# Raw-engine DLRM tower: embedding gathers, packed split-precision pair interactions and a three-layer MLP in four super-tile turns

A Trainium2 kernel in raw Bass, reviewed for correctness before it was run.

## The reference

~~~python
import numpy as np
import jax
import jax.numpy as jnp
def _softmax(x, axis=-1):
    return jax.nn.softmax(x, axis=axis)
def _gelu(x):
    return jax.nn.gelu(x, approximate=True)
def _silu(x):
    return jax.nn.silu(x)
def _sigmoid(x):
    return jax.nn.sigmoid(x)
def _layernorm(x, axis=-1, eps=1e-05):
    m = jnp.mean(x, axis=axis, keepdims=True)
    v = jnp.var(x, axis=axis, keepdims=True)
    return (x - m) / jnp.sqrt(v + eps)
def _scatter_add(tgt, idx, src, axis=0):
    return tgt.at[idx].add(src)
def _segment_sum(src, seg, n):
    return jax.ops.segment_sum(src, seg, n)
kernel_name = 'mk_dlrm_tower_d1_rec_r8_1a6e3d'
def setup_inputs(seed: int=0):
    np.random.seed(seed)
    _w = jnp.asarray
    def _rec_inputs():
        import jax
        import jax.numpy as jnp
        _tk = jax.random.key(seed)
        ids = jnp.stack([jax.random.randint(jax.random.fold_in(_tk, 200 + f), (2048,), 0, v, jnp.int32) for f, v in enumerate([1250, 1250, 1000, 1000, 1000, 1000, 1250, 125000, 12500, 1000, 1250, 12500, 1000, 1250, 12500, 1250, 12500, 1000, 12500, 12500, 12500, 1000, 1250, 1250, 1000, 1000])], axis=1)
        tbl_0 = 0.05 * jax.random.normal(jax.random.fold_in(_tk, 500 + 0), (1250, 128), jnp.float32)
        tbl_1 = 0.05 * jax.random.normal(jax.random.fold_in(_tk, 500 + 1), (1250, 128), jnp.float32)
        tbl_2 = 0.05 * jax.random.normal(jax.random.fold_in(_tk, 500 + 2), (1000, 128), jnp.float32)
        tbl_3 = 0.05 * jax.random.normal(jax.random.fold_in(_tk, 500 + 3), (1000, 128), jnp.float32)
        tbl_4 = 0.05 * jax.random.normal(jax.random.fold_in(_tk, 500 + 4), (1000, 128), jnp.float32)
        tbl_5 = 0.05 * jax.random.normal(jax.random.fold_in(_tk, 500 + 5), (1000, 128), jnp.float32)
        tbl_6 = 0.05 * jax.random.normal(jax.random.fold_in(_tk, 500 + 6), (1250, 128), jnp.float32)
        tbl_7 = 0.05 * jax.random.normal(jax.random.fold_in(_tk, 500 + 7), (125000, 128), jnp.float32)
        tbl_8 = 0.05 * jax.random.normal(jax.random.fold_in(_tk, 500 + 8), (12500, 128), jnp.float32)
        tbl_9 = 0.05 * jax.random.normal(jax.random.fold_in(_tk, 500 + 9), (1000, 128), jnp.float32)
        tbl_10 = 0.05 * jax.random.normal(jax.random.fold_in(_tk, 500 + 10), (1250, 128), jnp.float32)
        tbl_11 = 0.05 * jax.random.normal(jax.random.fold_in(_tk, 500 + 11), (12500, 128), jnp.float32)
        tbl_12 = 0.05 * jax.random.normal(jax.random.fold_in(_tk, 500 + 12), (1000, 128), jnp.float32)
        tbl_13 = 0.05 * jax.random.normal(jax.random.fold_in(_tk, 500 + 13), (1250, 128), jnp.float32)
        tbl_14 = 0.05 * jax.random.normal(jax.random.fold_in(_tk, 500 + 14), (12500, 128), jnp.float32)
        tbl_15 = 0.05 * jax.random.normal(jax.random.fold_in(_tk, 500 + 15), (1250, 128), jnp.float32)
        tbl_16 = 0.05 * jax.random.normal(jax.random.fold_in(_tk, 500 + 16), (12500, 128), jnp.float32)
        tbl_17 = 0.05 * jax.random.normal(jax.random.fold_in(_tk, 500 + 17), (1000, 128), jnp.float32)
        tbl_18 = 0.05 * jax.random.normal(jax.random.fold_in(_tk, 500 + 18), (12500, 128), jnp.float32)
        tbl_19 = 0.05 * jax.random.normal(jax.random.fold_in(_tk, 500 + 19), (12500, 128), jnp.float32)
        tbl_20 = 0.05 * jax.random.normal(jax.random.fold_in(_tk, 500 + 20), (12500, 128), jnp.float32)
        tbl_21 = 0.05 * jax.random.normal(jax.random.fold_in(_tk, 500 + 21), (1000, 128), jnp.float32)
        tbl_22 = 0.05 * jax.random.normal(jax.random.fold_in(_tk, 500 + 22), (1250, 128), jnp.float32)
        tbl_23 = 0.05 * jax.random.normal(jax.random.fold_in(_tk, 500 + 23), (1250, 128), jnp.float32)
        tbl_24 = 0.05 * jax.random.normal(jax.random.fold_in(_tk, 500 + 24), (1000, 128), jnp.float32)
        tbl_25 = 0.05 * jax.random.normal(jax.random.fold_in(_tk, 500 + 25), (1000, 128), jnp.float32)
        _rk = jax.random.fold_in(_tk, 7)
        r_dense_x = -0.000514642 + 1.00011 * jax.random.normal(jax.random.fold_in(_rk, 101), (2048, 128), jnp.float32)
        W_top1 = 0.0456912 * jax.random.normal(jax.random.fold_in(_tk, 801), (479, 512), jnp.float32)
        W_top2 = 0.0441942 * jax.random.normal(jax.random.fold_in(_tk, 802), (512, 256), jnp.float32)
        W_top3 = 0.0625 * jax.random.normal(jax.random.fold_in(_tk, 803), (256, 1), jnp.float32)
        b_top1 = jnp.zeros((512,), jnp.float32)
        b_top2 = jnp.zeros((256,), jnp.float32)
        return (r_dense_x, ids, tbl_0, tbl_1, tbl_2, tbl_3, tbl_4, tbl_5, tbl_6, tbl_7, tbl_8, tbl_9, tbl_10, tbl_11, tbl_12, tbl_13, tbl_14, tbl_15, tbl_16, tbl_17, tbl_18, tbl_19, tbl_20, tbl_21, tbl_22, tbl_23, tbl_24, tbl_25, W_top1, b_top1, W_top2, b_top2, W_top3)
    r_dense_x, ids, tbl_0, tbl_1, tbl_2, tbl_3, tbl_4, tbl_5, tbl_6, tbl_7, tbl_8, tbl_9, tbl_10, tbl_11, tbl_12, tbl_13, tbl_14, tbl_15, tbl_16, tbl_17, tbl_18, tbl_19, tbl_20, tbl_21, tbl_22, tbl_23, tbl_24, tbl_25, W_top1, b_top1, W_top2, b_top2, W_top3 = _rec_inputs()
    def _L0_rec_setup():
        import jax, jax.numpy as jnp
        import numpy as np
        F = 26
        D = 128
        B = 2048
        _TRIU_I, _TRIU_J = np.triu_indices(F + 1, k=1)
        _TRIU_I = jnp.asarray(_TRIU_I)
        _TRIU_J = jnp.asarray(_TRIU_J)
        key = jax.random.key(seed)
        k1, k2 = jax.random.split(key)
        sparse_x = jax.random.normal(k1, (B, F, D), dtype=jnp.float32)
        dense_x = jax.random.normal(k2, (B, D), dtype=jnp.float32)
        return {'sparse_x': sparse_x, 'dense_x': dense_x}
    _L0_rec_all = _L0_rec_setup()
    _L0_rec_in = {k: v for k, v in _L0_rec_all.items() if k in ()}
    del _L0_rec_all
    return {'r_dense_x': r_dense_x, 'ids': ids, 'tbl_0': tbl_0, 'tbl_1': tbl_1, 'tbl_2': tbl_2, 'tbl_3': tbl_3, 'tbl_4': tbl_4, 'tbl_5': tbl_5, 'tbl_6': tbl_6, 'tbl_7': tbl_7, 'tbl_8': tbl_8, 'tbl_9': tbl_9, 'tbl_10': tbl_10, 'tbl_11': tbl_11, 'tbl_12': tbl_12, 'tbl_13': tbl_13, 'tbl_14': tbl_14, 'tbl_15': tbl_15, 'tbl_16': tbl_16, 'tbl_17': tbl_17, 'tbl_18': tbl_18, 'tbl_19': tbl_19, 'tbl_20': tbl_20, 'tbl_21': tbl_21, 'tbl_22': tbl_22, 'tbl_23': tbl_23, 'tbl_24': tbl_24, 'tbl_25': tbl_25, 'W_top1': W_top1, 'b_top1': b_top1, 'W_top2': W_top2, 'b_top2': b_top2, 'W_top3': W_top3}
def reference(r_dense_x, ids, tbl_0, tbl_1, tbl_2, tbl_3, tbl_4, tbl_5, tbl_6, tbl_7, tbl_8, tbl_9, tbl_10, tbl_11, tbl_12, tbl_13, tbl_14, tbl_15, tbl_16, tbl_17, tbl_18, tbl_19, tbl_20, tbl_21, tbl_22, tbl_23, tbl_24, tbl_25, W_top1, b_top1, W_top2, b_top2, W_top3):
    import jax
    import jax.numpy as jnp
    def _L0_rec_ref(sparse_x, dense_x):
        import jax, jax.numpy as jnp
        import numpy as np
        F = 26
        D = 128
        B = 2048
        _TRIU_I, _TRIU_J = np.triu_indices(F + 1, k=1)
        _TRIU_I = jnp.asarray(_TRIU_I)
        _TRIU_J = jnp.asarray(_TRIU_J)
        combined = jnp.concatenate([sparse_x, dense_x[:, None, :]], axis=1)
        interact = jnp.einsum('bfd,bgd->bfg', combined, combined)
        return interact[:, _TRIU_I, _TRIU_J]
    e = jnp.stack([tbl_0[ids[:, 0]], tbl_1[ids[:, 1]], tbl_2[ids[:, 2]], tbl_3[ids[:, 3]], tbl_4[ids[:, 4]], tbl_5[ids[:, 5]], tbl_6[ids[:, 6]], tbl_7[ids[:, 7]], tbl_8[ids[:, 8]], tbl_9[ids[:, 9]], tbl_10[ids[:, 10]], tbl_11[ids[:, 11]], tbl_12[ids[:, 12]], tbl_13[ids[:, 13]], tbl_14[ids[:, 14]], tbl_15[ids[:, 15]], tbl_16[ids[:, 16]], tbl_17[ids[:, 17]], tbl_18[ids[:, 18]], tbl_19[ids[:, 19]], tbl_20[ids[:, 20]], tbl_21[ids[:, 21]], tbl_22[ids[:, 22]], tbl_23[ids[:, 23]], tbl_24[ids[:, 24]], tbl_25[ids[:, 25]]], axis=1)
    z = _L0_rec_ref(e, r_dense_x)
    z = z.reshape(z.shape[0], -1)
    h = jnp.concatenate([z, r_dense_x], axis=1)
    h = jnp.maximum(h @ W_top1 + b_top1, 0.0)
    h = jnp.maximum(h @ W_top2 + b_top2, 0.0)
    y = h @ W_top3
    return y
_drawn_inputs = setup_inputs
def setup_inputs(seed=0):
    import zlib
    import numpy as np
    out = dict(_drawn_inputs(seed))
    spreads = {'b_top1': (0.0, 0.1), 'b_top2': (0.0, 0.1)}
    factors = {}
    for name, (base, spread) in spreads.items():
        noise = np.random.default_rng([zlib.crc32(name.encode()), seed]).standard_normal(out[name].shape)
        drawn = base * np.exp(spread * noise) if base else spread * noise
        out[name] = jnp.asarray(drawn.astype(out[name].dtype))
    for name, factor in factors.items():
        out[name] = (out[name] * factor).astype(out[name].dtype)
    return out
~~~

## The kernel

A first version; none has passed the check yet.

The kernel computes the whole tower for 2048 samples in four turns of 512. Pool gathers 26 embedding rows per sample, TensorE transposes them, and one float32r matmul pair computes four samples' 27×27 products. Each fp32 value is split into a rounded high part and a remainder: the Gram stage keeps `half·half + half·low`, and adding its transpose restores the symmetric product at half scale, which doubled first-layer weights undo. Three dense layers follow on transposed activations, and hand-written semaphores connect five engine streams.

~~~python
import concourse.bass as bass
from concourse import mybir
from contextlib import ExitStack
def dlrm_tower_kernel(nc, x, ids, tables, w1, b1, w2, b2, w3, out):
    fp32 = mybir.dt.float32
    f32r = mybir.dt.float32r
    i32 = mybir.dt.int32
    u32 = mybir.dt.uint32
    ALU = mybir.AluOpType
    ACT = mybir.ActivationFunctionType
    B, D = x.shape
    NT = len(tables)
    F = NT + 1
    TILE = 128
    SUPER = 4
    TURNS = B // (TILE * SUPER)
    AHEAD = 2
    UNIT = 2
    UNITS = SUPER // UNIT
    COLS = TILE * SUPER
    FP = 32
    FM = 28
    S = 4
    GT = TILE // S
    GB = 4
    BANK = 512
    BATCH = 2 * GB
    BATCHES = UNIT * GT // BATCH
    PAIRS = F * (F - 1) // 2
    ZC = 3
    ZR = PAIRS // ZC
    H1 = w1.shape[1]
    H2 = w2.shape[1]
    N1 = H1 // 128
    N2 = H2 // 128
    GROUPS = [(g, min(4, F - g)) for g in range(0, F, 4)]
    NG = len(GROUPS)
    MB = [(j, min(4, F - j)) for j in range(0, F, 4)]
    ctx = ExitStack()
    with ctx:
        def sb(name, shape, dt):
            return ctx.enter_context(nc.sbuf_tensor(name, shape, dt))
        def sem(name):
            return ctx.enter_context(nc.semaphore(name))
        idx = sb("idx", [128, AHEAD, NT], i32)
        emb = sb("emb", [128, AHEAD, F, D], fp32)
        ident = sb("ident", [128, 128], fp32)
        half = sb("half", [128, UNIT * TILE, FP], f32r)
        low = sb("low", [128, UNIT * TILE, FP], f32r)
        den_h = sb("den_h", [128, S, TILE], f32r)
        den_l = sb("den_l", [128, S, TILE], f32r)
        gram = sb("gram", [128, SUPER * GT, FM], fp32)
        full = sb("full", [128, F, S, FP], fp32)
        tri = sb("tri", [128, S, PAIRS], fp32)
        z_h = sb("z_h", [ZR, ZC, COLS], f32r)
        z_l = sb("z_l", [ZR, ZC, COLS], f32r)
        h1_x = sb("h1_x", [128, 2, COLS], fp32)
        h1_h = sb("h1_h", [128, N1, COLS], f32r)
        h1_l = sb("h1_l", [128, N1, COLS], f32r)
        h2 = sb("h2", [128, N2, COLS], fp32)
        y = sb("y", [1, 2, COLS], fp32)
        w_raw = full[:].rearrange("p j s f -> p (j s f)")
        w1z_raw = w_raw[:ZR, 0:ZC * H1].rearrange("p (c n) -> p c n", c=ZC)
        w1d_raw = w_raw[:, ZC * H1:(ZC + 1) * H1]
        w2_raw = w_raw[:, (ZC + 1) * H1:(ZC + 1) * H1 + N1 * H2].rearrange("p (c n) -> p c n", c=N1)
        w1z_h = sb("w1z_h", [ZR, ZC, H1], f32r)
        w1z_l = sb("w1z_l", [ZR, ZC, H1], f32r)
        w1d_h = sb("w1d_h", [128, H1], f32r)
        w1d_l = sb("w1d_l", [128, H1], f32r)
        w2_h = sb("w2_h", [128, N1, H2], f32r)
        w2_l = sb("w2_l", [128, N1, H2], f32r)
        w3_sb = sb("w3_sb", [128, N2], fp32)
        b1_sb = sb("b1_sb", [128, N1], fp32)
        b2_sb = sb("b2_sb", [128, N2], fp32)
        ps_in = ctx.enter_context(nc.psum_tensor("ps_in", [128, 2, BANK], fp32))
        ps_gr = ctx.enter_context(nc.psum_tensor("ps_gr", [128, 2, 2, BANK], fp32))
        ps_mx = ctx.enter_context(nc.psum_tensor("ps_mx", [128, 2, BANK], fp32))
        ids_in = [sem(f"ids_in{t}") for t in range(AHEAD)]
        dense_in = [sem(f"dense_in{t}") for t in range(AHEAD)]
        rows_in = [[sem(f"rows_in{t}_{g}") for g in range(NG)] for t in range(AHEAD)]
        emb_free = [sem(f"emb_free{t}") for t in range(AHEAD)]
        tile_begun = sem("tile_begun")
        weights_in = sem("weights_in")
        small_in = sem("small_in")
        zeroed = sem("zeroed")
        ident_zeroed = sem("ident_zeroed")
        ident_made = sem("ident_made")
        w_high = sem("w_high")
        w_split = sem("w_split")
        turned = sem("turned")
        half_made = sem("half_made")
        low_made = sem("low_made")
        gram_done = sem("gram_done")
        gram_act = sem("gram_act")
        gram_dve = sem("gram_dve")
        mid_done = sem("mid_done")
        mid_out = sem("mid_out")
        tri_made = sem("tri_made")
        z_done = sem("z_done")
        z_high = sem("z_high")
        z_low = sem("z_low")
        l1_done = sem("l1_done")
        h1_high = sem("h1_high")
        h1_full = sem("h1_full")
        h1_low = sem("h1_low")
        l2_done = sem("l2_done")
        h2_made = sem("h2_made")
        l3_done = sem("l3_done")
        y_made = sem("y_made")
        y_out = sem("y_out")
        block = ctx.enter_context(nc.Block())
        NB = SUPER * NG
        NGB = UNITS * BATCHES
        NMB = len(MB)
        SLOTS = 2
        MIX_ORDER = [("mid", k) for k in range(NMB)] + [("z", k) for k in range(ZC)] + \
                    [("l1", k) for k in range(N1)] + [("l2", k) for k in range(N2)] + [("l3", 0)]
        NMIX = len(MIX_ORDER)
        mix_slot = {what: n % SLOTS for n, what in enumerate(MIX_ORDER)}
        if NMIX % SLOTS:
            last_slot = mix_slot[("l3", 0)]
            assert last_slot == 0
        def gathered(w):
            first, n = GROUPS[w]
            return sum(f < NT for f in range(first, first + n))
        def own_block(k, s):
            src = ps_gr[s * FP:(s + 1) * FP, k % SLOTS, :, 0:GB * S * FM] \
                .rearrange("p b (g s j) -> p b g s j", g=GB, s=S)[:, :, :, s, :]
            dst = gram[s * FP:(s + 1) * FP, k * BATCH:(k + 1) * BATCH, :] \
                .rearrange("p (b g) j -> p b g j", b=2)
            return dst, src
        @block.sync
        def _(sp):
            sp.dma_start(w3_sb[:], w3[:, :]).then_inc(small_in, 16)
            sp.dma_start(b1_sb[:], b1[:, :]).then_inc(small_in, 16)
            sp.dma_start(b2_sb[:], b2[:, :]).then_inc(small_in, 16)
            with sp.Fori(0, TURNS) as i:
                for t in range(SUPER):
                    slot, turn = t % AHEAD, i * (SUPER // AHEAD) + t // AHEAD
                    sp.wait_ge(emb_free[slot], turn)
                    at = (i * SUPER + t) * TILE
                    sp.dma_start(idx[:, slot, :], ids[bass.ds(at, TILE), :]).then_inc(ids_in[slot], 16)
                    sp.dma_start(emb[:, slot, NT, :], x[bass.ds(at, TILE), :]).then_inc(dense_in[slot], 16)
                sp.wait_ge(y_made, i + 1)
                sp.dma_start(out[0:1, bass.ds(i * COLS, COLS)], y[0:1, 0, :]).then_inc(y_out, 16)
            sp.wait_ge(y_out, 16 * TURNS)
        @block.gpsimd
        def _(pool):
            pool.wait_ge(ident_zeroed, 1)
            nc.gpsimd.affine_select(out=ident[:], in_=ident[:], compare_op=ALU.not_equal, fill=1.0, base=0,
                                    pattern=[[-1, 128]], channel_multiplier=1).then_inc(ident_made, 1)
            with pool.Fori(0, TURNS) as i:
                for t in range(SUPER):
                    slot, turn = t % AHEAD, i * (SUPER // AHEAD) + t // AHEAD
                    pool.wait_ge(ids_in[slot], 16 * (turn + 1))
                    pool.wait_ge(emb_free[slot], turn)
                    pool.sem_inc(tile_begun, 1)
                    for f in range(NT):
                        pool.indirect_dma_start(
                            emb[:, slot, f, :], None, tables[f],
                            bass.IndirectOffsetOnAxis(ap=idx[:, slot, f:f + 1].bitcast(u32), axis=0),
                        ).then_inc(rows_in[slot][f // 4], 16)
        @block.tensor
        def _(pe):
            pe.wait_ge(ident_made, 1)
            pe.wait_ge(zeroed, 1)
            pe.wait_ge(small_in, 48)
            pe.wait_ge(w_split, 3)
            with pe.Fori(0, TURNS) as i:
                for u in range(UNITS):
                    for h in range(UNIT):
                        t = u * UNIT + h
                        slot, turn = t % AHEAD, i * (SUPER // AHEAD) + t // AHEAD
                        for w, (first, n) in enumerate(GROUPS):
                            k = t * NG + w
                            pe.wait_ge(rows_in[slot][w], 16 * gathered(w) * (turn + 1))
                            if first + n == F:
                                pe.wait_ge(dense_in[slot], 16 * (turn + 1))
                            if k >= SLOTS:
                                pe.wait_ge(low_made, i * NB + k - SLOTS + 1)
                            else:
                                pe.wait_ge(low_made, i * NB)
                            for f in range(n):
                                ins = nc.tensor.transpose(ps_in[:, k % SLOTS, f * TILE:(f + 1) * TILE],
                                                          emb[:, slot, first + f, :], ident[:])
                            ins.then_inc(turned, 1)
                    pe.wait_ge(low_made, i * NB + (u + 1) * UNIT * NG)
                    for b in range(BATCHES):
                        k = u * BATCHES + b
                        done = i * NGB + k - SLOTS + 1 if k >= SLOTS else i * NGB
                        pe.wait_ge(gram_act, done)
                        pe.wait_ge(gram_dve, done)
                        for q in range(BATCH):
                            s0 = (b * BATCH + q) * S
                            o = ps_gr[:, k % SLOTS, q // GB, (q % GB) * S * FM:(q % GB + 1) * S * FM]
                            nc.tensor.matmul(o, half[:, s0:s0 + S, :], half[:, s0:s0 + S, 0:FM],
                                             start=True, stop=False)
                            ins = nc.tensor.matmul(o, half[:, s0:s0 + S, :], low[:, s0:s0 + S, 0:FM],
                                                   start=False, stop=True)
                        ins.then_inc(gram_done, 1)
                pe.wait_ge(gram_act, (i + 1) * NGB)
                pe.wait_ge(gram_dve, (i + 1) * NGB)
                for m, (j0, n) in enumerate(MB):
                    if m >= SLOTS:
                        pe.wait_ge(mid_out, i * NMB + m - SLOTS + 1)
                    for j in range(n):
                        ins = nc.tensor.transpose(ps_mx[:, mix_slot[("mid", m)], j * 128:(j + 1) * 128],
                                                  gram[:, :, j0 + j], ident[:])
                    ins.then_inc(mid_done, 1)
                pe.wait_ge(mid_out, (i + 1) * NMB)
                pe.wait_ge(tri_made, i + 1)
                for c in range(ZC):
                    if c >= SLOTS:
                        pe.wait_ge(z_low, i * ZC + c - SLOTS + 1)
                    for s in range(S):
                        ins = nc.tensor.transpose(ps_mx[:ZR, mix_slot[("z", c)], s * 128:(s + 1) * 128],
                                                  tri[:, s, c * ZR:(c + 1) * ZR], ident[:])
                    ins.then_inc(z_done, 1)
                pe.wait_ge(z_low, (i + 1) * ZC)
                for n in range(N1):
                    if n >= SLOTS:
                        pe.wait_ge(h1_high, i * N1 + n - SLOTS + 1)
                    o = ps_mx[:, mix_slot[("l1", n)], :]
                    cols = slice(n * 128, (n + 1) * 128)
                    terms = [(w1d_h[:, cols], den_h[:, :, :]), (w1d_h[:, cols], den_l[:, :, :]),
                             (w1d_l[:, cols], den_h[:, :, :])]
                    for c in range(ZC):
                        terms += [(w1z_h[:, c, cols], z_h[:, c, :]), (w1z_h[:, c, cols], z_l[:, c, :]),
                                  (w1z_l[:, c, cols], z_h[:, c, :])]
                    for k, (w, v) in enumerate(terms):
                        ins = nc.tensor.matmul(o, w, v, start=k == 0, stop=k == len(terms) - 1)
                    ins.then_inc(l1_done, 1)
                pe.wait_ge(h1_low, (i + 1) * N1)
                for n in range(N2):
                    o = ps_mx[:, mix_slot[("l2", n)], :]
                    cols = slice(n * 128, (n + 1) * 128)
                    terms = []
                    for c in range(N1):
                        terms += [(w2_h[:, c, cols], h1_h[:, c, :]), (w2_h[:, c, cols], h1_l[:, c, :]),
                                  (w2_l[:, c, cols], h1_h[:, c, :])]
                    for k, (w, v) in enumerate(terms):
                        ins = nc.tensor.matmul(o, w, v, start=k == 0, stop=k == len(terms) - 1)
                    ins.then_inc(l2_done, 1)
                pe.wait_ge(h2_made, (i + 1) * N2)
                for c in range(N2):
                    ins = nc.tensor.matmul(ps_mx[0:1, mix_slot[("l3", 0)], :], w3_sb[:, c:c + 1], h2[:, c, :],
                                           start=c == 0, stop=c == N2 - 1)
                ins.then_inc(l3_done, 1)
                pe.wait_ge(y_made, i + 1)
        @block.scalar
        def _(act):
            act.dma_start(w1z_raw, w1[0:PAIRS, :].rearrange("(c p) n -> p c n", p=ZR)).then_inc(weights_in, 16)
            act.dma_start(w1d_raw, w1[PAIRS:PAIRS + D, :]).then_inc(weights_in, 16)
            act.dma_start(w2_raw, w2.rearrange("(c p) n -> p c n", p=128)).then_inc(weights_in, 16)
            act.wait_ge(weights_in, 48)
            nc.scalar.activation(w1z_h[:], w1z_raw, ACT.Copy, scale=2.0).then_inc(w_high, 1)
            nc.scalar.activation(w1d_h[:], w1d_raw, ACT.Copy).then_inc(w_high, 1)
            nc.scalar.activation(w2_h[:], w2_raw, ACT.Copy).then_inc(w_high, 1)
            act.wait_ge(small_in, 48)
            act.wait_ge(zeroed, 1)
            with act.Fori(0, TURNS) as i:
                for u in range(UNITS):
                    act.wait_ge(gram_done, i * NGB + u * BATCHES)
                    for h in range(UNIT):
                        for w, (first, n) in enumerate(GROUPS):
                            k = (u * UNIT + h) * NG + w
                            act.wait_ge(turned, i * NB + k + 1)
                            src = ps_in[:, k % SLOTS, 0:n * TILE].rearrange("d (f b) -> d f b", b=TILE)
                            if first + n == F:
                                g0 = (u * UNIT + h) * GT
                                nc.scalar.activation(
                                    den_h[:, :, g0:g0 + GT],
                                    src[:, n - 1, :].rearrange("d (g s) -> d s g", s=S), ACT.Copy
                                ).then_inc(emb_free[h % AHEAD], 1)
                            dst = half[:, h * TILE:(h + 1) * TILE, first:first + n].rearrange("d b f -> d f b")
                            nc.scalar.activation(dst, src, ACT.Copy, scale=0.5).then_inc(half_made, 1)
                    for b in range(BATCHES):
                        k = u * BATCHES + b
                        act.wait_ge(gram_done, i * NGB + k + 1)
                        for s in range(0, 2):
                            ins = nc.scalar.copy(*own_block(k, s))
                        ins.then_inc(gram_act, 1)
                for m, (j0, n) in enumerate(MB):
                    act.wait_ge(mid_done, i * NMB + m + 1)
                    nc.scalar.copy(full[:, j0:j0 + n, :, :].rearrange("p j s f -> p (j s f)"),
                                   ps_mx[:, mix_slot[("mid", m)], 0:n * 128]).then_inc(mid_out, 1)
                for c in range(ZC):
                    act.wait_ge(z_done, i * ZC + c + 1)
                    nc.scalar.copy(z_h[:, c, :], ps_mx[:ZR, mix_slot[("z", c)], :]).then_inc(z_high, 1)
                for n in range(N1):
                    act.wait_ge(h1_full, i * N1 + n + 1)
                    nc.scalar.activation(h1_h[:, n, :], ps_mx[:, mix_slot[("l1", n)], :], ACT.Relu,
                                         bias=b1_sb[:, n:n + 1]).then_inc(h1_high, 1)
                for n in range(N2):
                    act.wait_ge(l2_done, i * N2 + n + 1)
                    nc.scalar.activation(h2[:, n, :], ps_mx[:, mix_slot[("l2", n)], :], ACT.Relu,
                                         bias=b2_sb[:, n:n + 1]).then_inc(h2_made, 1)
        @block.vector
        def _(dve):
            nc.vector.memset(ident[:], 0.0).then_inc(ident_zeroed, 1)
            nc.vector.memset(half[:, :, F:FP].bitcast(fp32), 0.0)
            nc.vector.memset(low[:, :, F:FP].bitcast(fp32), 0.0).then_inc(zeroed, 1)
            dve.wait_ge(weights_in, 48)
            dve.wait_ge(w_high, 3)
            nc.vector.scalar_tensor_tensor(w1z_l[:], w1z_raw, 2.0, w1z_h[:].bitcast(fp32), ALU.mult,
                                           ALU.subtract).then_inc(w_split, 1)
            nc.vector.tensor_tensor(w1d_l[:], w1d_raw, w1d_h[:].bitcast(fp32), ALU.subtract).then_inc(w_split, 1)
            nc.vector.tensor_tensor(w2_l[:], w2_raw, w2_h[:].bitcast(fp32), ALU.subtract).then_inc(w_split, 1)
            dve.wait_ge(small_in, 48)
            with dve.Fori(0, TURNS) as i:
                for u in range(UNITS):
                    for h in range(UNIT):
                        for w, (first, n) in enumerate(GROUPS):
                            k = (u * UNIT + h) * NG + w
                            dve.wait_ge(half_made, i * NB + k + 1)
                            src = ps_in[:, k % SLOTS, 0:n * TILE].rearrange("d (f b) -> d f b", b=TILE)
                            if first + n == F:
                                g0 = (u * UNIT + h) * GT
                                nc.vector.tensor_tensor(
                                    den_l[:, :, g0:g0 + GT],
                                    src[:, n - 1, :].rearrange("d (g s) -> d s g", s=S),
                                    den_h[:, :, g0:g0 + GT].bitcast(fp32), ALU.subtract)
                            at = (slice(None), slice(h * TILE, (h + 1) * TILE), slice(first, first + n))
                            nc.vector.scalar_tensor_tensor(
                                low[at].rearrange("d b f -> d f b"),
                                half[at].rearrange("d b f -> d f b").bitcast(fp32), -2.0, src,
                                ALU.mult, ALU.add).then_inc(low_made, 1)
                    for b in range(BATCHES):
                        k = u * BATCHES + b
                        dve.wait_ge(gram_done, i * NGB + k + 1)
                        for s in range(2, S):
                            ins = nc.vector.tensor_copy(*own_block(k, s))
                        ins.then_inc(gram_dve, 1)
                dve.wait_ge(mid_out, (i + 1) * NMB)
                for j in range(1, F):
                    at = j * (j - 1) // 2
                    ins = nc.vector.tensor_tensor(tri[:, :, at:at + j], full[:, j, :, 0:j],
                                                  full[:, 0:j, :, j].rearrange("p a s -> p s a"), ALU.add)
                ins.then_inc(tri_made, 1)
                for c in range(ZC):
                    dve.wait_ge(z_high, i * ZC + c + 1)
                    nc.vector.tensor_tensor(z_l[:, c, :], ps_mx[:ZR, mix_slot[("z", c)], :],
                                            z_h[:, c, :].bitcast(fp32), ALU.subtract).then_inc(z_low, 1)
                for n in range(N1 + 1):
                    if n < N1:
                        dve.wait_ge(l1_done, i * N1 + n + 1)
                        dve.wait_ge(h1_low, i * N1 + max(n - 1, 0))
                        nc.vector.tensor_scalar(h1_x[:, n % 2, :], ps_mx[:, mix_slot[("l1", n)], :],
                                                b1_sb[:, n:n + 1], 0.0, ALU.add, ALU.max).then_inc(h1_full, 1)
                    if n > 0:
                        dve.wait_ge(h1_high, i * N1 + n)
                        dve.wait_ge(h1_full, i * N1 + n)
                        nc.vector.tensor_tensor(h1_l[:, n - 1, :], h1_x[:, (n - 1) % 2, :],
                                                h1_h[:, n - 1, :].bitcast(fp32), ALU.subtract).then_inc(h1_low, 1)
                dve.wait_ge(l3_done, i + 1)
                dve.wait_ge(y_out, 16 * i)
                nc.vector.tensor_copy(y[0:1, 0, :].rearrange("o (p s) -> o s p", s=S),
                                      ps_mx[0:1, mix_slot[("l3", 0)], :].rearrange("o (s p) -> o s p", s=S)
                                      ).then_inc(y_made, 1)
_INS = ["r_dense_x", "ids"] + [f"tbl_{t}" for t in range(26)] + ["W_top1", "b_top1", "W_top2", "b_top2", "W_top3"]
def kernel(**inputs):
    import numpy as _np
    import concourse.bacc as _bacc
    from concourse import mybir as _mybir
    from concourse.bass_utils import run_bass_kernel_spmd as _run
    nt = inputs["ids"].shape[1]
    lay = {name: _np.asarray(inputs[name]) for name in _INS}
    row = {}
    for a in range(nt + 1):
        for b in range(a + 1, nt + 1):
            row[a, b] = len(row)
    order = [row[a, b] for b in range(nt + 1) for a in range(b)]
    order += list(range(len(row), lay["W_top1"].shape[0]))
    lay["W_top1"] = lay["W_top1"][order]
    lay["b_top1"] = lay["b_top1"].reshape(-1, 128).T
    lay["b_top2"] = lay["b_top2"].reshape(-1, 128).T
    lay["W_top3"] = lay["W_top3"].reshape(-1, 128).T
    nc = _bacc.Bacc("TRN2", target_bir_lowering=False, num_devices=1)
    arrays, args = {}, []
    for name in _INS:
        a = _np.ascontiguousarray(lay[name])
        arrays[f"in_{name}"] = a
        args.append(nc.dram_tensor(f"in_{name}", a.shape, _mybir.dt.from_np(a.dtype), kind="ExternalInput").ap())
    rows = lay["r_dense_x"].shape[0]
    out = nc.dram_tensor("out_y", (1, rows), _mybir.dt.float32, kind="ExternalOutput").ap()
    x, ids, tables = args[0], args[1], args[2:2 + nt]
    w1, b1, w2, b2, w3 = args[2 + nt:]
    dlrm_tower_kernel(nc, x, ids, tables, w1, b1, w2, b2, w3, out)
    r = _run(nc, [arrays], core_ids=[0])
    return r.results[0]["out_y"].reshape(rows, 1)
~~~

## The check

The check is the build for the chip, then a run in the instruction-level simulator with its race detector on. The run must end, and the outputs must be finite and agree with the reference within bounds. The ways it can end:

A. it passes
B. a data race: two accesses to the same memory (SBUF, PSUM or DRAM) that nothing orders, a PSUM bank conflict among them
C. a semaphore race: a wait that different increments can meet, or an increment or clear that is not ordered with a wait and can change what the wait sees
D. deadlock or hang: instructions wait on each other for ever, whether the build finds the cycle, the simulator stops, or the run times out
E. NaN or inf turns up in an output or on the way
F. wrong values: finite, but they differ from the reference by more than the check allows
G. a read of memory that was never written or still holds another tile's data, or an access out of bounds
H. the build refuses the kernel: no space, an operand or instruction that the hardware rules do not allow, or a check of the builder such as low-precision accumulation
I. the chip stops the program with an error

## The review, before the run

**Space.** SBUF adds up to about 197,350 bytes per partition. The largest items are `half` and `low` at 32,768 each, `emb` at 27,648, `gram` at 14,336 and `full` at 13,824. The Trainium skill's SBUF page gives about 208 KiB usable, so this fits. PSUM takes 2+4+2 = 8 banks. The raw weights borrowed from `full` need 3072 of its 3456 words.

**Gather slots.** A slot is refilled after `wait_ge(emb_free[slot], turn)`. ACT raises it once per tile, on the `den_h` copy, which follows `turned` for that tile's last group. PE has then read every row, having waited on all seven `rows_in` semaphores, so `idx` is free too. Groups count 4×16 per use and the last 2×16, matching `gathered(w)`. Each slot is used twice per turn, matching `turn = i*2 + t//2`.

**ps_in.** PE writes bank k%2 after `low_made >= i*28 + k - 1`, so item k-2 is finished. DVE reads only after ACT's `half_made`, so the two never read one bank together.

**half and low.** There is one copy per unit. ACT rewrites `half` after `gram_done >= i*16 + u*8`. DVE has passed the same count in its batch loop before it rewrites `low`. PE starts a unit's Gram only after `low_made` reaches `(u+1)*14`.

**ps_gr.** PE waits on both `gram_act` and `gram_dve` at k-1. ACT and DVE read the same banks at once, but ACT takes partitions 0–63 and DVE 64–127. The skill's PSUM page puts collisions per bank and 32-partition quadrant, so this is legal. Each bank holds four 112-column products; each start/stop pair closes before the next start clears the written bits.

**ps_mx.** Slots alternate over 17 uses:
- mid 0–6 use 0,1,0,1,0,1,0, and z uses 1,0,1.
- l1 uses 0,1,0,1, l2 uses 0,1, and l3 uses 0.
- The odd count makes the next mid 0 reuse slot 0, which PE's closing `wait_ge(y_made, i + 1)` covers.
- Stage changes wait on `mid_out`, `z_low`, `h1_low` and `h2_made`.
- An l1 bank is read by DVE, then by ACT after `h1_full`; PE reuses it after `h1_high`.

**Same-engine hazards.** DVE reads back its own `h1_x` after waiting on `h1_full`, and rewrites a slot only after `h1_low >= n-1`. `full`, `tri`, `z_*`, `den_*`, `h1_h`, `h1_l` and `h2` are rewritten only behind a later PE increment that follows their readers. `w_raw` is overwritten after `w_split` → PE → `mid_done`. `y` waits on `y_out`.

**Deadlock.** The chains run forward only. For h1: l1 0 and 1 need no `h1_high`, DVE subtracts item 0 at n=1, and that frees n=2. SP waits on `y_made` only after issuing all four tile loads.

**Layout.** Sample 4G+s is kept through `gram`, `den_h`, z columns (s, G) and the final `(p s)` view. The host's `order` matches `at = j*(j-1)//2`. `full[G,j,s,f]` is M[f,j], so `tri` is M+Mᵀ.

**Unwritten reads.** Features 27–31 of `half` and `low` are zeroed, and PE waits on `zeroed`. All 128 rows of `gram` are written, `full` is filled by the seven mids, and `tri` is filled over 351 columns.

**Numerics.** Only low·low is dropped. Dense inputs, weights, z and h1 keep high·high plus both cross terms. Layer 3 is fp32.

**Least trusted.** The float32r handling comes first: padding zeroed through `.bitcast(fp32)`, three-dimensional moving operands against two-dimensional outputs, and bitcasts of rearranged views. A builder rule on float32r producers or shapes would refuse the kernel. FM = 28 keeps inner runs even, which suggests care. Next is the reliance on in-order completion, where `den_l` and the `half` memset are covered by a later instruction's increment.

Chances: A 0.66, B 0.08, C 0.03, D 0.04, E 0.01, F 0.04, G 0.02, H 0.11, I 0.01.
Forecast: A

## The result

The version passed the check.

## Why

No earlier try or run with a part left out is shown. The pass settles the outcome, and the reasons below come from the code. Every slip named here is not run.

**Turns.** SP issues a turn's four tile loads and then stops at `sp.wait_ge(y_made, i + 1)`. The next turn's `idx` loads therefore follow the last DVE copy of this turn. Pool waits on `ids_in` and PE waits on `rows_in`, so no work on new data crosses the turn boundary. This closes the cross-turn reuse of `half`, `low`, `gram`, `full`, `tri`, `den_*`, `z_*`, `h1_*` and `ps_mx`. The closing `pe.wait_ge(y_made, i + 1)` covers the same reuse of slot 0 a second time.

**Embedding slots.** Within a turn each slot is filled twice. `emb_free` rises on the `den_h` copy, which ACT issues after `turned` for the last group of the tile. PE has then transposed all 27 rows. If the increment sat on the first group, Pool could overwrite rows that PE had not yet read.

**ps_in.** `pe.wait_ge(low_made, i * NB + k - SLOTS + 1)` frees a bank only after its second reader. DVE starts after `half_made`, so the two readers take turns. Waiting on `half_made` in PE instead would leave DVE reading a bank that PE writes.

**ps_gr.** Two engines read one bank pair at the same time. ACT takes `range(0, 2)`, which is partitions 0–63, and DVE takes `range(2, S)`, which is partitions 64–127. The stride `FP = 32` makes each sample block one quadrant. PE waits on both `gram_act` and `gram_dve`. With only one of them, PE could overwrite quadrants that the other engine was still reading.

**ps_mx.** There are 17 uses on two slots. Inside l1, DVE reads first, `h1_full` releases ACT, and `h1_high` releases PE. Releasing PE on `h1_full` would let it write while ACT reads. Between z and l1, `pe.wait_ge(z_low, (i + 1) * ZC)` protects both the banks and the operands `z_h` and `z_l`.

**Semaphore counts.** `rows_in` is shared by up to four gathers. The waited value is the full total, `16 * gathered(w) * (turn + 1)`, and the next round cannot start before `emb_free`. A partial sum therefore cannot meet the wait.

**Numbers.** With hi the rounded value and `low = x - 2*half`, a block holds 0.25 hi·hi plus 0.5 hi·low. Adding the transposed entry gives 0.5 hi·hi + 0.5(hi·low + low·hi). `scale=2.0` on `w1z_h` and the 2.0 in `w1z_l` restore the full scale. Losing the 2.0 in `w1z_l`, with or without the other, would give finite but wrong outputs. Losing only the one on `w1z_h` would leave the two parts still summing to 2w, at a loss of precision, because the dropped low·low term would no longer be small.

**Memory.** Padding features 27–31 are zeroed before PE starts. That fills every row of `gram`, so the transposes read no unwritten byte.

**What stays open.** Several results carry no increment that their reader waits on and rely on a later instruction of the same engine. `den_l` is covered by `low_made`. For DVE's read of `den_h`, `half_made` is the cover. The first `own_block` copy and all but the last `tri` add are also of this kind. The pass shows that the race detector accepted these; the text does not show by which rule. It likewise shows that the build accepted the float32r operands and bitcasts, but not how much precision the split adds or how much margin is left.

## On a chip

The simulator pass does not show how float32r rounds on a chip, nor what any of the waits cost in time; no run shown covers either. The Trainium skill's PSUM page says that engine-attached increments fire on completion and that the ScalarE and VectorE queues are strict FIFO, which supports the increments placed on a later instruction, but no run on a chip is shown. That page also limits collisions to one bank and quadrant, so the split reads of `ps_gr` should be legal there.

## The review in hindsight

The forecast was right. The step that decided it was walking each PSUM bank to its second reader: `low_made` for `ps_in`, both Gram semaphores for `ps_gr`, and `h1_full` then `h1_high` for `ps_mx`. The quadrant argument for simultaneous ACT and DVE reads was also needed, and it was made with partition numbers.

Two gaps are real, though neither changed the letter. The review closed cross-turn reuse buffer by buffer and did not notice that SP's in-loop wait on `y_made` serialises the turns by itself.

It also listed in-order reliance as `den_l` and the `half` memset only. The same reliance covers `den_h`, whose own increment goes to `emb_free` while DVE waits on `half_made`, the first `own_block` copies, the earlier `tri` adds, and PE's transposes and matmuls before the last of each group. Reading which instruction each `.then_inc` is attached to would have shown the full list.

## What to carry to other kernels

When two engines read one PSUM bank, find the last reader and check that the writer waits on that one, or on both if they run side by side. Side-by-side reads need different 32-partition quadrants, so check first and last partitions with numbers. Where several DMAs share a semaphore, check that the wait asks for the full total and that the next round cannot start earlier. For every buffer, note which instruction actually carries the increment that its reader waits on.
